# A change to a kernel

A Trainium2 kernel in raw Bass. Each change is traced through the code before it is run; then its result is given, and at the end why.

## The inputs

From the reference program:

~~~python
kernel_name = 'mk_cond_seq_d4_seqx_r4_8f9353'
~~~

The reference program's inputs, by name, type and shape:

~~~text
x: float32 [8, 512, 256]
cond_2048: float32 [8, 512]
itok_S_0_1023: int32 [512]
mask_BxSx1_fk1: float32 [8, 512, 1]
mask_BxS_ff1: float32 [8, 512]
L0_cond_ln_w: float32 [256]
L0_cond_ln_b: float32 [256]
L0_cond_Wq: float32 [256, 256]
L0_cond_bq: float32 [256]
L0_cond_Wk: float32 [256, 256]
L0_cond_bk: float32 [256]
L0_cond_Wv: float32 [256, 256]
L0_cond_bv: float32 [256]
L0_cond_W_emb: float32 [512, 512]
L0_cond_b_emb: float32 [512]
L0_cond_ln2_w: float32 [256]
L0_cond_ln2_b: float32 [256]
L0_cond_W_out: float32 [256, 256]
L0_cond_b_out: float32 [256]
L1_cond_ln_g: float32 [256]
L1_cond_ln_b: float32 [256]
L1_cond_ada_w: float32 [768, 512]
L1_cond_ada_b: float32 [768]
L1_cond_in_proj_w: float32 [1024, 256]
L1_cond_conv_w: float32 [512, 4]
L1_cond_conv_b: float32 [512]
L1_cond_x_proj_w: float32 [96, 512]
L1_cond_dt_proj_w: float32 [512, 64]
L1_cond_dt_proj_b: float32 [512]
L1_cond_A_log: float32 [512, 16]
L1_cond_D_param: float32 [512]
L1_cond_out_proj_w: float32 [256, 512]
L2_cond_norm_w: float32 [256]
L2_cond_norm_b: float32 [256]
L2_cond_q_w: float32 [256, 256]
L2_cond_q_b: float32 [256]
L2_cond_k_w: float32 [256, 256]
L2_cond_k_b: float32 [256]
L2_cond_v_w: float32 [256, 256]
L2_cond_v_b: float32 [256]
L2_cond_emb_w: float32 [512, 512]
L2_cond_emb_b: float32 [512]
L2_cond_sb_norm_w: float32 [256]
L2_cond_sb_norm_b: float32 [256]
L2_cond_out_w: float32 [256, 256]
L2_cond_out_b: float32 [256]
L3_cond_W_ada: float32 [512, 768]
L3_cond_b_ada: float32 [768]
L3_cond_gamma: float32 [256]
L3_cond_beta: float32 [256]
L3_cond_W_in: float32 [256, 1024]
L3_cond_conv_w: float32 [512, 1, 4]
L3_cond_conv_b: float32 [512]
L3_cond_W_xp: float32 [512, 96]
L3_cond_W_dt: float32 [64, 512]
L3_cond_b_dt: float32 [512]
L3_cond_A_log: float32 [512, 16]
L3_cond_D_param: float32 [512]
L3_cond_W_out: float32 [512, 256]
~~~

## The kernel

This version passes the check below. Parts that the changes do not touch are left out, as marked.

~~~python
from contextlib import ExitStack
import numpy as np
import concourse.bass as bass
from concourse import mybir
F32 = mybir.dt.float32
I32 = mybir.dt.int32
BF16 = mybir.dt.bfloat16
ALU = mybir.AluOpType
ACT = mybir.ActivationFunctionType
AX = mybir.AxisListType
P = 128
B, T, D = 8, 512, 256
TB = T // P
DH = D // P
# ... lines 15 to 18 left out
H2 = 16
W2 = D // H2
DI = 512
JB = DI // P
# ... lines 23 to 27 left out
MASKED = 1000000.0
VEC_LAYOUT = {}
# ... lines 30 to 50 left out
        self.eng, self.sem, self.per, self.base, self.n = eng, sem, per, b * per, 0
# ... lines 52 to 69 left out
def setup_block(nc, io, keep):
    with ExitStack() as ctx:
        sb = lambda name, shape: ctx.enter_context(nc.sbuf_tensor(name, shape, F32))
        sems = Semaphores(nc, ctx)
        sem = lambda name: sems(name)
# ... lines 75 to 81 left out
        ps = ctx.enter_context(nc.psum_tensor("su_ps", [P, 4, 2 * DH * B], F32))
        ps_gate = ctx.enter_context(nc.psum_tensor("su_ps_gate", [P, 2, D], F32))
        vecs, rows, ident, ones, eps, coef = (keep[k] for k in ("vecs", "rows", "ident", "ones", "eps", "coef"))
# ... lines 85 to 87 left out
        with nc.Block("setup") as block:
# ... lines 89 to 111 left out
            def _(pe):
# ... lines 113 to 115 left out
                for l, name in enumerate(STYLE):
                    for part in range(2 * DH):
                        first = part if name in ("L0", "L2") else (part + DH) % (2 * DH)
# ... lines 119 to 131 left out
            def _(dve):
# ... lines 133 to 135 left out
                for l, name in enumerate(STYLE):
                    two = "2" if name in ("L0", "L2") else ""
                    bias = vecs[:, VEC_LAYOUT[name + "_scale_b"][0]:VEC_LAYOUT[name + "_scale_b"][0] + DH]
# ... lines 139 to 156 left out
def linear_attention(nc, io, keep):
    with ExitStack() as ctx:
        sb = lambda name, shape: ctx.enter_context(nc.sbuf_tensor("l0_" + name, shape, F32))
        sems = Semaphores(nc, ctx)
        sem = lambda name: sems("l0_" + name)
        pb = lambda name: ctx.enter_context(nc.psum_tensor("l0_" + name, [P, 2, T], F32))
        vecs, rows, ident, ones, eps, coef = (keep[k] for k in ("vecs", "rows", "ident", "ones", "eps", "coef"))
# ... lines 164 to 167 left out
        mask_add = sb("mask_add", [1, 2, T])
# ... lines 169 to 172 left out
        stats, moments, rstd = sb("stats", [P, TB, 6]), sb("moments", [P, TB, 2]), sb("rstd", [P, TB])
        stats2, moments2, rstd2 = sb("stats2", [P, TB, 6]), sb("moments2", [P, TB, 2]), sb("rstd2", [P, TB])
# ... lines 175 to 187 left out
        moments_ok, rstd_ok, xn_ok, xn_tr, xnT_ok, madd_ok = (
            sem("moments"), sem("rstd"), sem("xn"), sem("xn_tr"), sem("xnT"), sem("madd"))
        q_mm, k_mm, v_mm, q_sub, q_exp, q_ok, kmax_ok, kexp_ok, k_tr, ktok_ok, v_ok, rks_ok = (
            sem("q_mm"), sem("k_mm"), sem("v_mm"), sem("q_sub"), sem("q_exp"), sem("q_ok"), sem("kmax"), sem("kexp"),
            sem("k_tr"), sem("ktok"), sem("v_ok"), sem("rks"))
        att_mm, att_ok, q_tr, qT_ok, y_mm, m2_ok, rstd2_ok, yn_ok, yn_tr, hT_ok, o_mm, res_ok, a_steps, v_steps = (
            sem("att_mm"), sem("att_ok"), sem("q_tr"), sem("qT_ok"), sem("y_mm"), sem("m2"), sem("rstd2"), sem("yn"),
            sem("yn_tr"), sem("hT"), sem("o_mm"), sem("res"), sem("a_steps"), sem("v_steps"))
# ... lines 196 to 199 left out
        with nc.Block("layer0") as block:
# ... lines 201 to 289 left out
            def _(act):
                act.sem_inc(hT_ok, 1)
                act.wait_ge(w_in, 32)
                with act.Fori(0, B // 2) as pair:
                    for p in range(2):
# ... lines 295 to 300 left out
                        for h in range(DH):
                            last = act.activation(xnT[:, h, :], ps_t[:, h, :], ACT.Identity, scale=vec(vecs, "L0_ln_w")[:, h:h + 1],
                                                  bias=vec(vecs, "L0_ln_b")[:, h:h + 1])
# ... lines 304 to 323 left out
                        for h in range(DH):
                            last = act.activation(hT[:, h, :], ps_t[:, h, :], ACT.Silu, scale=coef[:, 0, 0, h, bass.ds(b, 1)],
                                                  bias=coef[:, 0, 1, h, bass.ds(b, 1)])
# ... lines 327 to 329 left out
            def _(pe):
                pe.wait_ge(w_in, 32)
                with pe.Fori(0, B // 2) as pair:
                    for p in range(2):
# ... lines 334 to 346 left out
                        def project(dst, src, weight, bias):
                            for t in range(TB):
                                for k in range(DH):
                                    pe.matmul(dst[:, t, :], src[:, k, t * P:(t + 1) * P], weight[:, k, :], start=(k == 0), stop=False)
                                last = pe.matmul(dst[:, t, :], ones[0:1, 0:P], bias, start=False, stop=True)
                            return last
# ... lines 353 to 402 left out
def mamba(nc, io, keep, layer, src, dst, gathered):
# ... lines 404 to 406 left out
    with ExitStack() as ctx:
        sb = lambda name, shape, dt=F32: ctx.enter_context(nc.sbuf_tensor(pre + name, shape, dt))
        sems = Semaphores(nc, ctx)
        sem = lambda name: sems(pre + name)
        vecs, ident, eps, coef = (keep[k] for k in ("vecs", "ident", "eps", "coef"))
# ... lines 412 to 415 left out
        stats, moments, rstd = sb("stats", [P, TB, 6]), sb("moments", [P, TB, 2]), sb("rstd", [P, TB])
# ... lines 417 to 441 left out
        ps_y = ctx.enter_context(nc.psum_tensor(pre + "ps_y", [P, JB, T], F32))
        ps_dbu = ctx.enter_context(nc.psum_tensor(pre + "ps_dbu", [P, DBU_RING, T], F32))
        misc = ctx.enter_context(nc.psum_tensor(pre + "misc", [P, T], F32))
        w_ld, a_exp_ok, pad_ok, x_ld, idx_ld, idx_ok = sem("w_ld"), sem("a_exp"), sem("pad"), sem("x_ld"), sem("idx_ld"), sem("idx_ok")
        mom_ok, rstd_ok, xn_ok, xn_tr, mod_ok = sem("mom"), sem("rstd"), sem("xn"), sem("xn_tr"), sem("mod")
# ... lines 447 to 453 left out
        y_ok, yg_ok, out_mm, og_ok, res_ld, res_ok, stored, y_st, yr_ld = (
# ... lines 455 to 459 left out
        def first(b):
            return isinstance(b, int) and b == 0
        def early(b):
            return isinstance(b, int) and b < 2
# ... lines 464 to 470 left out
        with nc.Block(f"layer{layer}") as block:
# ... lines 472 to 535 left out
            def _(act):
                act.activation(a_neg[:], vec(vecs, L + "_A_log"), ACT.Exp).then_inc(a_exp_ok, 1)
                act.wait_ge(a_ok, 1)
                def ln_rstd(b):
                    chain = Chain(act, prep_a, 2, b)
                    act.wait_ge(mom_ok, b + 1)
                    chain.link(act.activation(rstd[:], moments[:, :, 1], ACT.Ln, bias=eps[:]))
                    act.activation(rstd[:], rstd[:], ACT.Exp, scale=-0.5).then_inc(rstd_ok, 1)
                    return chain
                def mod(b, half):
                    act.wait_ge(xn_tr, b * DH + half + 1)
                    act.activation(modT[:, half, :], misc[:], ACT.Identity, scale=coef[:, li, 0, half, bass.ds(b, 1)],
                                   bias=coef[:, li, 1, half, bass.ds(b, 1)]).then_inc(mod_ok, 1)
# ... lines 549 to 609 left out
            def _(dve):
# ... lines 611 to 616 left out
                def ln_stats(b):
                    dve.wait_ge(x_ld, (b + 1) * 16 * x_loads)
                    for t in range(TB):
                        last = dve.bn_stats(stats[:, t, :], x_in[:, t, :])
                    last.then_inc(prep_v, 1)
                    dve.wait_ge(prep_v, b * PREP_V + 1)
                    dve.sem_inc(passed_v, 1)
                    for t in range(TB):
                        last = dve.bn_aggr(moments[:, t, :], stats[:, t, :])
                    last.then_inc(mom_ok, 1)
                def ln_apply(b):
                    dve.wait_ge(rstd_ok, b + 1)
                    for t in range(TB):
                        last = dve.tensor_scalar(x_in[:, t, :], x_in[:, t, :], moments[:, t, 0:1], rstd[:, t:t + 1], ALU.subtract, ALU.mult)
                    last.then_inc(xn_ok, 1)
# ... lines 632 to 696 left out
            def _(pool):
                pool.sem_inc(hc_ok, CREDIT)
                pool.sem_inc(res_ok, CREDIT)
                if gathered:
                    pool.wait_ge(idx_ld, 32)
                def gather_x(b):
                    if not first(b):
                        pool.wait_ge(xn_tr, b * DH)
                        pool.sem_inc(passed_p, 1)
                        pool.tensor_scalar(idx_x[:], idx_x[:], float(T), None, ALU.add).then_inc(idx_ok, 1)
                        pool.wait_ge(idx_ok, b)
                        pool.sem_inc(passed_p, 1)
                    for t in range(TB):
                        pool.indirect_dma_start(x_in[:, t, :], None, src[:, :], bass.IndirectOffsetOnAxis(ap=idx_x[:, t:t + 1], axis=0)).then_inc(x_ld, 16)
                def silu_gate(b, p):
                    pool.wait_ge(u_ok, b * 2 + 2)
                    for j in range(JB):
                        pool.wait_ge(y_ok, b * JB + j + 1)
                        pool.tensor_tensor(y[:, j, :], y[:, j, :], z[:, p, j, :], ALU.mult).then_inc(yg_ok, 1)
                def residual(b, tp):
# ... lines 717 to 719 left out
                    pool.tensor_tensor(res[:, 2 * tp:2 * tp + 2, :], res[:, 2 * tp:2 * tp + 2, :], og[:, tp, :, :], ALU.add).then_inc(res_ok, 1)
                def gather_y(b, p):
                    pool.wait_ge(y_st, b * OUT_PARTS * 16 + OUT_PARTS * 16 + 16)
                    pool.wait_ge(res_ok, b + CREDIT)
                    pool.sem_inc(passed_p, 1)
                    for t in range(TB):
                        pool.indirect_dma_start(y_rows[:, t, :], None, y_dram[p], bass.IndirectOffsetOnAxis(ap=idx[:, t:t + 1], axis=0)).then_inc(yr_ld, 16)
                def residual_rows(b):
                    pool.wait_ge(yr_ld, (b + 1) * 16 * TB)
                    pool.wait_ge(res_ld, b * 16 + 16)
                    pool.tensor_tensor(res[:], res[:], y_rows[:], ALU.add).then_inc(res_ok, 1)
                def body(b, p, has_post, has_prep):
                    for s in range(UNITS):
# ... lines 733 to 744 left out
                        pool.tensor_tensor(hc[:, s % HC_RING, :], h[:, s % H_RING, :], c_all[:, (n // C_GROUP) % 2, n % C_GROUP, :], ALU.mult).then_inc(hc_ok, 1)
# ... lines 746 to 756 left out
            def _(pe):
                pe.wait_ge(w_ld, 16 * 5)
                pe.sem_inc(dbu_ok, CREDIT)
                pe.sem_inc(sum_ok, CREDIT)
                pe.sem_inc(out_mm, 1)
                def xn_half(b, half, after_post):
                    pe.wait_ge(xn_ok, b + 1)
                    if half:
                        pe.wait_ge(mod_ok, b * DH + 1)
                    elif after_post:
                        pe.wait_ge(og_ok, b * OUT_PARTS - OUT_PARTS)
                    elif not first(b):
                        pe.wait_ge(duT_ok, b * TB)
                    for t in range(TB):
                        last = pe.transpose(misc[:, t * P:(t + 1) * P], x_in[:, t, half * P:(half + 1) * P], ident[:])
                    last.then_inc(xn_tr, 1)
# ... lines 773 to 793 left out
                def dt_proj(b, p, j):
# ... lines 795 to 798 left out
                    pe.matmul(misc[:], w_dt[:, j * P:(j + 1) * P], x_dbl[0:R, p, :], start=True, stop=True).then_inc(dt_mm, 1)
# ... lines 800 to 828 left out
                def add_unit(b, s, has_post):
                    n, j = s // JB, s % JB
                    if n == 0 and has_post:
                        pe.wait_ge(y_ok, b * JB - JB + j + 1)
                    pe.wait_ge(hc_ok, b * UNITS + s + 1 + CREDIT)
                    pe.matmul(ps_y[:, j, :], ident[:], hc[:, s % HC_RING, :], start=(n == 0), stop=(n == N - 1), skip_group_check=True).then_inc(sum_ok, 1)
                LAG = 3
                def body(b, p, has_post, has_prep):
                    for s in range(UNITS):
# ... lines 838 to 841 left out
                        for t in range(TB):
                            last = pe.transpose(ps_dbu[:, dbu_slot(s), t * P:(t + 1) * P], dub[:, n % 2, t, j * P:(j + 1) * P], ident[:])
                        last.then_inc(dbu_ok, 1)
                        if s >= LAG:
                            add_unit(b, s - LAG, has_post)
                        if has_post and s in (6, 10):
                            out_proj(b - 1, (s - 6) // 4)
                        if has_prep:
                            prep_step(s, b + 1, 1 - p, has_post)
                    for s in range(UNITS - LAG, UNITS):
                        add_unit(b, s, has_post)
                for s in range(UNITS):
                    prep_step(s, 0, 0, False)
                batches(pe, body)
                for tp in range(OUT_PARTS):
                    out_proj(B - 1, tp)
        sems.clear(f"layer{layer}_clear")
# ... lines 859 to 864 stand in the diff
MASK_AT = len(Q_PARTS) * W2
MAX_AT = MASK_AT + 3
STACK = MAX_AT + 3
HALF_USES = PAIRS * TB // 2
def softmax_attention(nc, io, keep):
    with ExitStack() as ctx:
        sb = lambda name, shape, dt=F32: ctx.enter_context(nc.sbuf_tensor("l2_" + name, shape, dt))
        sems = Semaphores(nc, ctx)
        sem = lambda name: sems("l2_" + name)
        vecs, rows, ident, ones, eps, coef = (keep[k] for k in ("vecs", "rows", "ident", "ones", "eps", "coef"))
# ... lines 875 to 896 stand in the diff
        ps_y = ctx.enter_context(nc.psum_tensor("l2_ps_y", [P, T], F32))
        misc = ctx.enter_context(nc.psum_tensor("l2_misc", [P, T], F32))
        w_ld, fill_ok, mask_ok, mask_p1, mask_p2, mask_p3, mask_st = (
            sem("w_ld"), sem("fill"), sem("mask"), sem("mask_p1"), sem("mask_p2"), sem("mask_p3"), sem("mask_st"))
        x_ld, mom_ok, rstd_ok, xn_ok, xn_tr, xnT_ok = sem("x_ld"), sem("mom"), sem("rstd"), sem("xn"), sem("xn_tr"), sem("xnT")
# ... lines 902 to 910 stand in the diff
        st_ok, ln_a, ln_b, passed = sem("st"), sem("ln_a"), sem("ln_b"), sem("passed")
        OUT = TB // 2
        def row(name):
            r = ROWS.index(name)
# ... lines 915 to 921 stand in the diff
            return isinstance(b, int) and b < 2
        def batches(body):
            def one(eng):
                body(0, 0, False, True, True)
                with eng.Fori(0, 2) as two:
# ... lines 927 to 929 left out
                body(B - 2, (B - 2) % 2, True, True, False)
                body(B - 1, (B - 1) % 2, True, False, False)
            return one
        with nc.Block("layer2") as block:
            @block.sync
# ... lines 935 to 941 stand in the diff
                        sp.wait_ge(xn_tr, b * DH)
                    sp.dma_start(x_in[:], rows_of(io["x2"], b)).then_inc(x_ld, 16)
                def parts_out(b, p):
                    sp.wait_ge(p3_ok, b * 2 * DH + 2 * DH)
                    for i in range(2):
                        for a in range(3):
                            sp.dma_start(io["parts"][p, i, a, :, :].rearrange("(g p) t -> p g t", p=P), parts[:, i, a, :, :]).then_inc(parts_st, 16)
                def stack(b, p):
                    sp.wait_ge(parts_st, b * 96 + 96)
                    if not early(b):
                        sp.wait_ge(exp_ok, (b - 1) * PAIRS * TB + RING)
                    for i, (dst, order) in enumerate(((qs, Q_PARTS), (ks, K_PARTS))):
                        for s, a in enumerate(order):
                            sp.dma_start(dst[s * W2:(s + 1) * W2, p, :, :], io["parts"][p, i, a, :, :].rearrange("(h c) t -> c h t", c=W2)).then_inc(stack_ld, 16)
                    sp.dma_start(ks[MASK_AT:MASK_AT + 3, p, :, :], io["mask_parts"][bass.ds(b, 1), :, :].rearrange("b a t -> a b t").to_broadcast([3, H2, T])).then_inc(stack_ld, 16)
                def max_out(b, p, g):
                    sp.wait_ge(m3_ok, b * GROUPS + g + 1)
                    for a in range(3):
                        sp.dma_start(qs[MAX_AT + a:MAX_AT + a + 1, p, g * GH:(g + 1) * GH, :].rearrange("o h (t n) -> o (h t) n", n=P),
                                     m_parts[:, g, a, :]).then_inc(m_ld[g], 16)
# ... lines 962 to 964 left out
                def out(b):
                    sp.wait_ge(res_ok, b * OUT + OUT)
# ... lines 967 to 985 left out
                sp.wait_ge(mask_p3, 1)
                sp.dma_start(io["mask_parts"], mask_parts[:]).then_inc(mask_st, 16)
                sp.wait_ge(mask_st, 16)
                parts_out(0, 0)
                sp.wait_ge(fill_ok, 4)
# ... lines 991 to 997 left out
                sp.wait_ge(stored, 16 * B + 16)
            @block.gpsimd
            def _(pool):
                pool.memset(qs[MASK_AT:STACK, :, :, :], 1.0).then_inc(fill_ok, 1)
                pool.wait_ge(fill_ok, 1)
# ... lines 1003 to 1024 stand in the diff
                        last = dve.bn_stats(stats[:, t, :], x_in[:, t, :])
                    last.then_inc(st_ok, 1)
                    dve.wait_ge(st_ok, b + 1)
                    dve.sem_inc(passed, 1)
                    for t in range(TB):
                        last = dve.bn_aggr(moments[:, t, :], stats[:, t, :])
                    last.then_inc(mom_ok, 1)
                def ln_apply(b):
                    dve.wait_ge(rstd_ok, b + 1)
                    for t in range(TB):
                        last = dve.tensor_scalar(x_in[:, t, :], x_in[:, t, :], moments[:, t, 0:1], rstd[:, t:t + 1], ALU.subtract, ALU.mult)
                    last.then_inc(xn_ok, 1)
                def split(b, i, g):
# ... lines 1038 to 1048 stand in the diff
                    if not first(b):
                        dve.wait_ge(m_ld[g], b * 48)
# ... lines 1051 to 1061 stand in the diff
                    if u % (2 * TB) == 0 and not first(b):
# ... lines 1063 to 1084 stand in the diff
                    for t in range(TB):
                        last = dve.bn_aggr(moments2[:, t, :], stats2[:, t, :])
                    last.then_inc(mom2_ok, 1)
# ... lines 1088 to 1094 stand in the diff
                    dve.wait_ge(res_ld, b * 16 + 16)
                    dve.tensor_tensor(res[:, 2 * t:2 * t + 2, :], misc[:].rearrange("p (k d) -> p k d", d=D), res[:, 2 * t:2 * t + 2, :], ALU.add).then_inc(res_ok, 1)
                @batches
                def run(b, p, has_post, has_next, has_after):
                    n = 0
                    for i in range(2 * HALF_USES):
                        n += 1
                        if i < HALF_USES:
                            maximum(b, HALF_USES + i, n % RING)
                            n += 1
# ... lines 1105 to 1125 stand in the diff
                    ln_apply(b)
                    for i in range(2):
                        for g in range(DH):
                            split(b, i, g)
                stage_a(0)
                for u in range(HALF_USES):
                    maximum(0, u, u % RING)
                    if u == 10:
# ... lines 1134 to 1140 stand in the diff
                    result(B - 1, t)
            @block.scalar
            def _(act):
                act.wait_ge(w_ld, 48)
                act.wait_ge(fill_ok, 4)
                act.sem_inc(exp_ok, RING)
                def ln_rstd(b, mom, mom_sem, out, step, ok):
                    act.wait_ge(mom_sem, b + 1)
                    act.activation(out[:], mom[:, :, 1], ACT.Ln, bias=eps[:]).then_inc(step, 1)
                    act.wait_ge(step, b + 1)
                    act.activation(out[:], out[:], ACT.Exp, scale=-0.5).then_inc(ok, 1)
                def xnT_half(b, h):
                    act.wait_ge(xn_tr, b * DH + h + 1)
                    act.activation(xnT[:, h, :], misc[:], ACT.Identity, scale=vec(vecs, "L2_ln_w")[:, h:h + 1],
                                   bias=vec(vecs, "L2_ln_b")[:, h:h + 1]).then_inc(xnT_ok, 1)
                def first_part(b, i, g):
                    act.wait_ge(qk_mm, b * 2 * DH + i * DH + g + 1)
                    if i == 0 and g == 0 and not first(b):
                        act.wait_ge(parts_st, b * 96)
                    act.activation(parts[:, i, 0, g, :], misc[:], ACT.Identity, bias=vec(vecs, "L2_q_bias" if i == 0 else "L2_k_bias")[:, g:g + 1]).then_inc(p1_ok, 1)
# ... lines 1161 to 1167 stand in the diff
                    last.then_inc(v_ok, 1)
                def silu_half(b, h):
                    act.wait_ge(yn_tr, b * DH + h + 1)
                    act.activation(hT[:, h, :], misc[:], ACT.Silu, scale=coef[:, 2, 0, h, bass.ds(b, 1)],
                                   bias=coef[:, 2, 1, h, bass.ds(b, 1)]).then_inc(hT_ok, 1)
                @batches
                def run(b, p, has_post, has_next, has_after):
                    n = 0
# ... lines 1176 to 1195 stand in the diff
                        xnT_half(b, h)
                    for i in range(2):
                        for g in range(DH):
                            first_part(b, i, g)
                stage_a(0)
                for h in range(OUT):
                    v_part(0, 0, h)
                stage_a(1)
                run(act)
                ln_rstd(B - 1, moments2, mom2_ok, rstd2, ln_b, rstd2_ok)
                for h in range(DH):
                    silu_half(B - 1, h)
            @block.tensor
            def _(pe):
                pe.wait_ge(w_ld, 48)
                pe.wait_ge(fill_ok, 4)
                reader = [None]
                def take(ok, value):
                    if reader[0]:
                        pe.wait_ge(*reader[0])
                    reader[0] = (ok, value)
                def xn_half(b, h):
                    pe.wait_ge(xn_ok, b + 1)
                    take(xnT_ok, b * DH + h + 1)
                    for t in range(TB):
                        last = pe.transpose(misc[:, t * P:(t + 1) * P], x_in[:, t, h * P:(h + 1) * P], ident[:])
                    last.then_inc(xn_tr, 1)
                def project(b, i, g):
                    pe.wait_ge(xnT_ok, b * DH + DH)
                    take(rest_ok, b * 2 * DH + i * DH + g + 1)
                    weight = wq if i == 0 else wk
                    for k in range(DH):
                        last = pe.matmul(misc[:], weight[:, k, g * P:(g + 1) * P], xnT[:, k, :], start=(k == 0), stop=(k == DH - 1))
                    last.then_inc(qk_mm, 1)
                def tokens(src, weight, bias, h):
                    for t in (2 * h, 2 * h + 1):
                        o = misc[:, (t % 2) * D:(t % 2 + 1) * D]
                        for k in range(DH):
                            pe.matmul(o, src[:, k, t * P:(t + 1) * P], weight[:, k, :], start=(k == 0), stop=False)
                        last = pe.matmul(o, ones[0:1, 0:P], row(bias), start=False, stop=True)
                    return last
                def v_rows(b, h):
                    take(v_ok, b * OUT + h + 1)
                    tokens(xnT, wv, "L2_bv", h).then_inc(v_mm, 1)
                def max_rows(b, g):
                    pe.wait_ge(smax_ok, b * PAIRS * TB + (g + 1) * 2 * TB + RING)
                    take(mr_ok, b * GROUPS + g + 1)
                    pe.transpose(misc[0:GH * TB, 0:P], q_max[:, g, :, :].rearrange("p h t -> p (h t)"), ident[:]).then_inc(m_tr, 1)
                def yn_half(b, p, h):
# ... lines 1245 to 1266 stand in the diff
                        pe.wait_ge(stack_ld, (b + 1) * 16 * 13)
                    for i in range(2):
                        hd = 2 * pair + i
                        last = pe.matmul(ring[:, slot, i, :], qs[0:MAX_AT, p, hd, t * P:(t + 1) * P], ks[0:MAX_AT, p, hd, :], start=True, stop=True)
                    last.then_inc(s_mm, 1)
                def exp_scores(b, p, u, slot):
                    pair, t = u // TB, u % TB
                    if u % (2 * TB) == 0:
                        pe.wait_ge(m_ld[pair // 2], b * 48 + 48)
                    for i in range(2):
                        hd = 2 * pair + i
                        last = pe.matmul(ring[:, slot, i, :], ks[:, p, hd, t * P:(t + 1) * P], qs[:, p, hd, :], start=True, stop=True)
                    last.then_inc(exp_mm, 1)
                @batches
                def run(b, p, has_post, has_next, has_after):
                    U = PAIRS * TB
                    uses = []
                    def slot_free(n):
                        if n >= RING:
                            pe.wait_ge(*uses[n - RING])
# ... lines 1287 to 1294 stand in the diff
                        uses.append((exp_ok, b * U + i + 1 + RING))
                        if i < HALF_USES or has_next:
                            bb, u = (b, HALF_USES + i) if i < HALF_USES else (b + 1, i - HALF_USES)
# ... lines 1298 to 1319 stand in the diff
                        xn_half(b, h)
                    for i in range(2):
                        for g in range(DH):
                            project(b, i, g)
                stage_a(0)
                for h in range(OUT):
                    v_rows(0, h)
                for u in range(HALF_USES):
                    if u >= RING:
                        pe.wait_ge(smax_ok, u + 1)
                    max_scores(0, 0, u, u % RING)
                    if u == 9:
# ... lines 1332 to 1338 stand in the diff
                    project_out(B - 1, h)
        sems.clear("layer2_clear")
def build(nc, io):
    with ExitStack() as ctx:
        sb = lambda name, shape: ctx.enter_context(nc.sbuf_tensor(name, shape, F32))
        keep = {
            "vecs": sb("vecs", [P, NVEC]),
            "rows": sb("rows", [1, len(ROWS) * D]),
            "ident": sb("ident", [P, P]),
# ... lines 1348 to 1350 left out
            "x1_stored": [ctx.enter_context(nc.semaphore(f"x1_stored_{p}")) for p in ("even", "odd")],
# ... lines 1352 to 1411 left out
def kernel(**inputs):
# ... lines 1413 to 1415 left out
    arrays, io = {}, {}
    for name, a in _layout(inputs).items():
        arrays[f"in_{name}"] = a
        io[name] = nc.dram_tensor(f"in_{name}", a.shape, mybir.dt.from_np(a.dtype), kind="ExternalInput").ap()
    io["out"] = nc.dram_tensor("out_0_dram", (B * T, D), F32, kind="ExternalOutput").ap()
    for name in ("x1", "x2", "x3"):
        io[name] = nc.dram_tensor(name + "_dram", (B * T, D), F32).ap()
    for name in ("y_even", "y_odd"):
        io[name] = nc.dram_tensor(name + "_dram", (T, D), F32).ap()
    io["parts"] = nc.dram_tensor("parts_dram", (2, 2, 3, D, T), BF16).ap()
    io["mask_parts"] = nc.dram_tensor("mask_parts_dram", (B, 3, T), BF16).ap()
    io["gates"] = nc.dram_tensor("gates_dram", (2, B, D), F32).ap()
    io["c_rows"] = nc.dram_tensor("c_rows_dram", (2, N, T), F32).ap()
# ... lines 1429 to 1431 left out
~~~

## The check

Each version is built for the chip and then run in the instruction-level simulator with its race detector on. The run must end, and the outputs must be finite and agree with the reference within bounds. A version can fail by a data race, a semaphore race, a deadlock, NaN or inf, wrong values, a read of memory that it has not written, or a refusal by the build. The simulator fills memory that was never written with NaN and refuses most reads of bytes that still belong to an earlier tile.

## Change 1, to the kernel above

~~~diff
--- before.py
+++ after.py
@@ -859,6 +859,8 @@
 PAIRS = H2 // 2
 GROUPS = 4
 GH = H2 // GROUPS
+GU = 2 * TB
+V_COLS = P // GH
 RING = 3
 Q_PARTS = (0, 0, 1, 1, 0, 2)
 K_PARTS = (0, 1, 0, 1, 2, 0)
@@ -875,22 +877,23 @@
         w = sb("w", [P, DH, 4 * D])
         wq, wk, wv, wo = (w[:, :, i * D:(i + 1) * D] for i in range(4))
         mask_t = sb("mask_t", [P, B, TB])
-        mask_all, mask_add = sb("mask_all", [B, T]), sb("mask_add", [B, T])
         mask_parts = sb("mask_parts", [B, 3, T], BF16)
         x_in = sb("x_in", [P, TB, D])
         xnT = sb("xnT", [P, DH, T])
         stats, moments, rstd = sb("stats", [P, TB, 6]), sb("moments", [P, TB, 2]), sb("rstd", [P, TB])
         stats2, moments2, rstd2 = sb("stats2", [P, TB, 6]), sb("moments2", [P, TB, 2]), sb("rstd2", [P, TB])
         parts = sb("parts", [P, 2, 3, DH, T], BF16)
-        rest = sb("rest", [P, 2, DH, T])
+        rest = sb("rest", [P, T])
         qs, ks = sb("qs", [STACK, 2, H2, T], BF16), sb("ks", [STACK, 2, H2, T], BF16)
-        v = sb("v", [P, 2, TB, H2, W2 + 1])
+        v = sb("v", [P, 2, TB, H2, V_COLS])
         q_max = sb("q_max", [P, GROUPS, GH, TB])
         m_parts = sb("m_parts", [GH * TB, GROUPS, 3, P], BF16)
-        m_rest = sb("m_rest", [GH * TB, GROUPS, P])
-        probs = sb("probs", [P, 2, 2, TB, T])
-        inv_sum = sb("inv_sum", [P, 2, TB])
-        y = sb("y", [P, 2, TB, D])
+        m_rest = sb("m_rest", [GH * TB, P])
+        probs = sb("probs", [P, 2 * GH // 2, 2, TB, T])
+        mask_all, mask_add = probs[0:B, 0, 0, 0, :], probs[0:B, 0, 0, 1, :]
+        yT = sb("yT", [P, T])
+        inv_sum = sb("inv_sum", [P, TB, GH])
+        y = sb("y", [P, TB, D])
         hT = sb("hT", [P, DH, T])
         res = sb("res", [P, TB, D])
         ring = ctx.enter_context(nc.psum_tensor("l2_ring", [P, RING, 2, T], F32))
@@ -902,9 +905,9 @@
         qk_mm, p1_ok, rest_ok, p2_ok, p3_ok, parts_st, stack_ld = (
             sem("qk_mm"), sem("p1"), sem("rest"), sem("p2"), sem("p3"), sem("parts_st"), sem("stack_ld"))
         v_mm, v_ok = sem("v_mm"), sem("v")
-        s_mm, smax_ok, m_tr, m1_ok, mr_ok, m2p_ok, m3_ok, exp_mm, exp_ok, pv_ok, y_ok, inv_ok = (
+        s_mm, smax_ok, m_tr, m1_ok, mr_ok, m2p_ok, m3_ok, exp_mm, exp_ok, pv_ok, yt_ok, y_tr, y_ok, inv_ok = (
             sem("s_mm"), sem("smax"), sem("m_tr"), sem("m1"), sem("mr"), sem("m2p"), sem("m3"), sem("exp_mm"), sem("exp"), sem("pv"),
-            sem("y"), sem("inv"))
+            sem("yt"), sem("y_tr"), sem("y"), sem("inv"))
         m_ld = [sem(f"m_ld{g}") for g in range(GROUPS)]
         st2_ok, mom2_ok, rstd2_ok, yn_ok, yn_tr, hT_ok, o_mm, res_ld, res_ok, stored = (
             sem("st2"), sem("mom2"), sem("rstd2"), sem("yn"), sem("yn_tr"), sem("hT"), sem("o_mm"), sem("res_ld"), sem("res"), sem("stored"))
@@ -915,7 +918,7 @@
             return rows[:, r * D:(r + 1) * D]
         def rows_of(ap, b):
             return ap[bass.ds(b * T, T), :].rearrange("(k p) d -> p k d", p=P)
-        y_bank = ps_y[:, 0:2 * TB * (W2 + 1)].rearrange("p (h t c) -> p h t c", h=2, c=W2 + 1)
+        y_tok = misc[:].rearrange("p (t h c) -> p t h c", h=GH, c=V_COLS)
         def first(b):
             return isinstance(b, int) and b == 0
         def early(b):
@@ -935,7 +938,7 @@
             def _(sp):
                 sp.dma_start(w[:], io["L2_w"]).then_inc(w_ld, 16)
                 sp.dma_start(mask_t[:], io["mask2_t"]).then_inc(w_ld, 16)
-                sp.dma_start(mask_all[:], io["mask2_k"]).then_inc(w_ld, 16)
+                sp.dma_start(mask_all, io["mask2_k"]).then_inc(w_ld, 16)
                 sp.sem_inc(stored, 16)
                 def load_x(b):
                     if not first(b):
@@ -1003,22 +1006,21 @@
                 pool.memset(ks[MASK_AT:STACK, :, :, :], -1.0).then_inc(fill_ok, 1)
                 for p in range(2):
                     pool.wait_ge(fill_ok, 2 + p)
-                    pool.memset(v[:, p, :, :, W2], 1.0).then_inc(fill_ok, 1)
+                    pool.memset(v[:, p, :, :, W2:V_COLS], 1.0).then_inc(fill_ok, 1)
             @block.vector
             def _(dve):
                 dve.sem_inc(smax_ok, RING)
-                dve.sem_inc(y_ok, 1)
                 dve.wait_ge(fill_ok, 4)
                 dve.wait_ge(w_ld, 48)
-                dve.tensor_scalar(mask_add[:], mask_all[:], 1.0, MASKED, ALU.subtract, ALU.mult).then_inc(mask_ok, 1)
+                dve.tensor_scalar(mask_add, mask_all, 1.0, MASKED, ALU.subtract, ALU.mult).then_inc(mask_ok, 1)
                 dve.wait_ge(mask_ok, 1)
-                dve.tensor_copy(mask_parts[:, 0, :], mask_add[:]).then_inc(mask_p1, 1)
+                dve.tensor_copy(mask_parts[:, 0, :], mask_add).then_inc(mask_p1, 1)
                 dve.wait_ge(mask_p1, 1)
-                dve.tensor_tensor(mask_add[:], mask_add[:], mask_parts[:, 0, :], ALU.subtract).then_inc(mask_ok, 1)
+                dve.tensor_tensor(mask_add, mask_add, mask_parts[:, 0, :], ALU.subtract).then_inc(mask_ok, 1)
                 dve.wait_ge(mask_ok, 2)
-                dve.tensor_copy(mask_parts[:, 1, :], mask_add[:]).then_inc(mask_p2, 1)
+                dve.tensor_copy(mask_parts[:, 1, :], mask_add).then_inc(mask_p2, 1)
                 dve.wait_ge(mask_p2, 1)
-                dve.tensor_tensor(mask_parts[:, 2, :], mask_add[:], mask_parts[:, 1, :], ALU.subtract).then_inc(mask_p3, 1)
+                dve.tensor_tensor(mask_parts[:, 2, :], mask_add, mask_parts[:, 1, :], ALU.subtract).then_inc(mask_p3, 1)
                 def ln_stats(b):
                     dve.wait_ge(x_ld, b * 16 + 16)
                     for t in range(TB):
@@ -1038,11 +1040,13 @@
                     n = b * 2 * DH + i * DH + g + 1
                     bias = vec(vecs, "L2_q_bias" if i == 0 else "L2_k_bias")[:, g:g + 1]
                     dve.wait_ge(p1_ok, n)
-                    dve.scalar_tensor_tensor(rest[:, i, g, :], misc[:], bias, parts[:, i, 0, g, :], ALU.add, ALU.subtract).then_inc(rest_ok, 1)
+                    if not (first(b) and i + g == 0):
+                        dve.wait_ge(p3_ok, n - 1)
+                    dve.scalar_tensor_tensor(rest[:], misc[:], bias, parts[:, i, 0, g, :], ALU.add, ALU.subtract).then_inc(rest_ok, 1)
                     dve.wait_ge(rest_ok, n)
-                    dve.tensor_copy(parts[:, i, 1, g, :], rest[:, i, g, :]).then_inc(p2_ok, 1)
+                    dve.tensor_copy(parts[:, i, 1, g, :], rest[:]).then_inc(p2_ok, 1)
                     dve.wait_ge(p2_ok, n)
-                    dve.tensor_tensor(parts[:, i, 2, g, :], rest[:, i, g, :], parts[:, i, 1, g, :], ALU.subtract).then_inc(p3_ok, 1)
+                    dve.tensor_tensor(parts[:, i, 2, g, :], rest[:], parts[:, i, 1, g, :], ALU.subtract).then_inc(p3_ok, 1)
                 def max_parts(b, g):
                     n = b * GROUPS + g + 1
                     dve.wait_ge(m_tr, n)
@@ -1051,11 +1055,13 @@
                     ps = misc[0:GH * TB, 0:P]
                     dve.tensor_copy(m_parts[:, g, 0, :], ps).then_inc(m1_ok, 1)
                     dve.wait_ge(m1_ok, n)
-                    dve.tensor_tensor(m_rest[:, g, :], ps, m_parts[:, g, 0, :], ALU.subtract).then_inc(mr_ok, 1)
+                    if not (first(b) and g == 0):
+                        dve.wait_ge(m3_ok, n - 1)
+                    dve.tensor_tensor(m_rest[:], ps, m_parts[:, g, 0, :], ALU.subtract).then_inc(mr_ok, 1)
                     dve.wait_ge(mr_ok, n)
-                    dve.tensor_copy(m_parts[:, g, 1, :], m_rest[:, g, :]).then_inc(m2p_ok, 1)
+                    dve.tensor_copy(m_parts[:, g, 1, :], m_rest[:]).then_inc(m2p_ok, 1)
                     dve.wait_ge(m2p_ok, n)
-                    dve.tensor_tensor(m_parts[:, g, 2, :], m_rest[:, g, :], m_parts[:, g, 1, :], ALU.subtract).then_inc(m3_ok, 1)
+                    dve.tensor_tensor(m_parts[:, g, 2, :], m_rest[:], m_parts[:, g, 1, :], ALU.subtract).then_inc(m3_ok, 1)
                 def maximum(b, u, slot):
                     pair, t = u // TB, u % TB
                     dve.wait_ge(s_mm, b * PAIRS * TB + u + 1)
@@ -1063,22 +1069,25 @@
                         dve.wait_ge(m_tr, (b - 1) * GROUPS + pair // 2 + 1)
                     i = 2 * (pair % 2)
                     dve.tensor_reduce(q_max[:, pair // 2, i:i + 2, t], ring[:, slot, :, :], AX.X, ALU.max).then_inc(smax_ok, 1)
-                def quotient(b, p, pair):
-                    n = b * PAIRS + pair + 1
-                    dve.wait_ge(pv_ok, n)
-                    if pair == 0 and not early(b):
-                        dve.wait_ge(yn_ok, b - 1)
-                    dve.reciprocal(inv_sum[:], y_bank[:, :, :, W2]).then_inc(inv_ok, 1)
+                def products_out(b, g):
+                    n = b * GROUPS + g
+                    dve.wait_ge(pv_ok, n + 1)
+                    if not (first(b) and g == 0):
+                        dve.wait_ge(y_tr, n)
+                    dve.tensor_copy(yT[:], ps_y[:]).then_inc(yt_ok, 1)
+                def quotient(b, p, g):
+                    n = b * GROUPS + g + 1
+                    dve.wait_ge(y_tr, n)
+                    if g == 0 and not first(b):
+                        dve.wait_ge(yn_tr, b * DH)
+                    dve.reciprocal(inv_sum[:], y_tok[:, :, :, W2]).then_inc(inv_ok, 1)
                     dve.wait_ge(inv_ok, n)
-                    for i in range(2):
-                        c = (2 * pair + i) * W2
-                        last = dve.tensor_tensor(y[:, p, :, c:c + W2], y_bank[:, i, :, 0:W2],
-                                                 inv_sum[:, i, :].unsqueeze(2).to_broadcast([P, TB, W2]), ALU.mult)
-                    last.then_inc(y_ok, 1)
+                    dve.tensor_tensor(y[:, :, g * GH * W2:(g + 1) * GH * W2].rearrange("p t (h c) -> p t h c", c=W2), y_tok[:, :, :, 0:W2],
+                                      inv_sum[:].unsqueeze(3).to_broadcast([P, TB, GH, W2]), ALU.mult).then_inc(y_ok, 1)
                 def ln2_stats(b, p):
-                    dve.wait_ge(y_ok, b * PAIRS + PAIRS + 1)
-                    for t in range(TB):
-                        last = dve.bn_stats(stats2[:, t, :], y[:, p, t, :])
+                    dve.wait_ge(y_ok, b * GROUPS + GROUPS)
+                    for t in range(TB):
+                        last = dve.bn_stats(stats2[:, t, :], y[:, t, :])
                     last.then_inc(st2_ok, 1)
                     dve.wait_ge(st2_ok, b + 1)
                     dve.sem_inc(passed, 1)
@@ -1088,7 +1097,7 @@
                 def ln2_apply(b, p):
                     dve.wait_ge(rstd2_ok, b + 1)
                     for t in range(TB):
-                        last = dve.tensor_scalar(y[:, p, t, :], y[:, p, t, :], moments2[:, t, 0:1], rstd2[:, t:t + 1], ALU.subtract, ALU.mult)
+                        last = dve.tensor_scalar(y[:, t, :], y[:, t, :], moments2[:, t, 0:1], rstd2[:, t:t + 1], ALU.subtract, ALU.mult)
                     last.then_inc(yn_ok, 1)
                 def result(b, t):
                     dve.wait_ge(o_mm, b * OUT + t + 1)
@@ -1105,21 +1114,23 @@
                         elif has_next:
                             maximum(b + 1, i - HALF_USES, n % RING)
                             n += 1
-                        if i % TB == 3 and i > TB: quotient(b, p, i // TB - 1)
+                        if i in (14, 22, 30): products_out(b, i // GU - 1)
+                        if i in (15, 23, 31): quotient(b, p, i // GU - 1)
                         if i == 2: max_parts(b, 1)
                         if has_post:
-                            if i == 3: quotient(b - 1, 1 - p, PAIRS - 1)
-                            if i == 4: ln2_stats(b - 1, 1 - p)
-                            if i == 6: ln2_apply(b - 1, 1 - p)
-                            if i in (13, 14): result(b - 1, i - 13)
+                            if i == 6: products_out(b - 1, GROUPS - 1)
+                            if i == 7: quotient(b - 1, 1 - p, GROUPS - 1)
+                            if i == 8: ln2_stats(b - 1, 1 - p)
+                            if i == 10: ln2_apply(b - 1, 1 - p)
                         if i == 10: max_parts(b, 2)
+                        if has_post and i in (16, 17): result(b - 1, i - 16)
                         if i == 18: max_parts(b, 3)
                         if has_after:
-                            if i == 10: ln_stats(b + 2)
-                            if i == 12: ln_apply(b + 2)
-                            if i in (20, 22): split(b + 2, 0, (i - 20) // 2)
-                            if i == 24: split(b + 2, 1, 0)
-                            if i == 28: split(b + 2, 1, 1)
+                            if i == 12: ln_stats(b + 2)
+                            if i == 15: ln_apply(b + 2)
+                            if i in (20, 21): split(b + 2, 0, i - 20)
+                            if i == 22: split(b + 2, 1, 0)
+                            if i == 24: split(b + 2, 1, 1)
                         if i == 26 and has_next: max_parts(b + 1, 0)
                 def stage_a(b):
                     ln_stats(b)
@@ -1134,7 +1145,8 @@
                         max_parts(0, 0)
                 stage_a(1)
                 run(dve)
-                quotient(B - 1, (B - 1) % 2, PAIRS - 1)
+                products_out(B - 1, GROUPS - 1)
+                quotient(B - 1, (B - 1) % 2, GROUPS - 1)
                 ln2_stats(B - 1, (B - 1) % 2)
                 ln2_apply(B - 1, (B - 1) % 2)
                 for t in range(OUT):
@@ -1161,7 +1173,7 @@
                 def v_part(b, p, h):
                     act.wait_ge(v_mm, b * OUT + h + 1)
                     if h == 0 and not early(b):
-                        act.wait_ge(pv_ok, (b - 1) * PAIRS)
+                        act.wait_ge(pv_ok, (b - 1) * GROUPS)
                     for t in (2 * h, 2 * h + 1):
                         last = act.activation(v[:, p, t, :, 0:W2], misc[:, (t % 2) * D:(t % 2 + 1) * D].rearrange("p (h c) -> p h c", c=W2), ACT.Copy,
                                               scale=mask_t[:, bass.ds(b, 1), t])
@@ -1176,20 +1188,20 @@
                     for i in range(2 * HALF_USES):
                         pair, t = i // TB, i % TB
                         act.wait_ge(exp_mm, b * PAIRS * TB + i + 1)
-                        if t == 0 and not (first(b) and pair < 2):
-                            act.wait_ge(pv_ok, b * PAIRS + pair - 1)
-                        act.activation(probs[:, pair % 2, :, t, :], ring[:, n % RING, :, :], ACT.Exp).then_inc(exp_ok, 1)
+                        if i % GU == 0 and not (first(b) and i < 2 * GU):
+                            act.wait_ge(pv_ok, b * GROUPS + i // GU - 1)
+                        act.activation(probs[:, pair % GH, :, t, :], ring[:, n % RING, :, :], ACT.Exp).then_inc(exp_ok, 1)
                         n += 2 if i < HALF_USES or has_next else 1
-                        if has_next and i in (4, 6): v_part(b + 1, 1 - p, (i - 4) // 2)
+                        if has_next and i in (4, 5): v_part(b + 1, 1 - p, i - 4)
                         if has_post:
-                            if i == 5: ln_rstd(b - 1, moments2, mom2_ok, rstd2, ln_b, rstd2_ok)
-                            if i in (9, 11): silu_half(b - 1, (i - 9) // 2)
+                            if i == 9: ln_rstd(b - 1, moments2, mom2_ok, rstd2, ln_b, rstd2_ok)
+                            if i in (13, 14): silu_half(b - 1, i - 13)
                         if has_after:
-                            if i == 11: ln_rstd(b + 2, moments, mom_ok, rstd, ln_a, rstd_ok)
-                            if i in (16, 17): xnT_half(b + 2, i - 16)
-                            if i in (19, 21): first_part(b + 2, 0, (i - 19) // 2)
-                            if i == 23: first_part(b + 2, 1, 0)
-                            if i == 27: first_part(b + 2, 1, 1)
+                            if i == 14: ln_rstd(b + 2, moments, mom_ok, rstd, ln_a, rstd_ok)
+                            if i in (18, 19): xnT_half(b + 2, i - 18)
+                            if i in (20, 21): first_part(b + 2, 0, i - 20)
+                            if i == 22: first_part(b + 2, 1, 0)
+                            if i == 24: first_part(b + 2, 1, 1)
                 def stage_a(b):
                     ln_rstd(b, moments, mom_ok, rstd, ln_a, rstd_ok)
                     for h in range(DH):
@@ -1245,22 +1257,29 @@
                     pe.wait_ge(yn_ok, b + 1)
                     take(hT_ok, b * DH + h + 1)
                     for t in range(TB):
-                        last = pe.transpose(misc[:, t * P:(t + 1) * P], y[:, p, t, h * P:(h + 1) * P], ident[:])
+                        last = pe.transpose(misc[:, t * P:(t + 1) * P], y[:, t, h * P:(h + 1) * P], ident[:])
                     last.then_inc(yn_tr, 1)
                 def project_out(b, h):
                     pe.wait_ge(hT_ok, b * DH + DH)
                     take(res_ok, b * OUT + h + 1)
                     tokens(hT, wo, "L2_b_out", h).then_inc(o_mm, 1)
-                def times_v(b, p, pair):
-                    pe.wait_ge(exp_ok, b * PAIRS * TB + (pair + 1) * TB + RING)
-                    pe.wait_ge(v_ok, b * OUT + OUT)
-                    pe.wait_ge(y_ok, b * PAIRS + pair + 1)
-                    for i in range(2):
-                        for t in range(TB):
-                            for m in range(TB):
-                                last = pe.matmul(y_bank[:, i, t, :], probs[:, pair % 2, i, m, t * P:(t + 1) * P], v[:, p, m, 2 * pair + i, :],
-                                                 start=(m == 0), stop=(m == TB - 1))
-                    last.then_inc(pv_ok, 1)
+                def times_v(b, p, g, m):
+                    if m == 0:
+                        pe.wait_ge(exp_ok, b * PAIRS * TB + (g + 1) * GU + RING)
+                        pe.wait_ge(v_ok, b * OUT + OUT)
+                        if not (first(b) and g == 0):
+                            pe.wait_ge(yt_ok, b * GROUPS + g)
+                    for i in range(GH):
+                        last = pe.matmul(ps_y[i * V_COLS:(i + 1) * V_COLS, :], v[:, p, m, g * GH + i, :], probs[:, (2 * g + i // 2) % GH, i % 2, m, :],
+                                         start=(m == 0), stop=(m == TB - 1))
+                    if m == TB - 1:
+                        last.then_inc(pv_ok, 1)
+                def turn(b, g):
+                    pe.wait_ge(yt_ok, b * GROUPS + g + 1)
+                    take(y_ok, b * GROUPS + g + 1)
+                    for t in range(TB):
+                        last = pe.transpose(misc[:, t * P:(t + 1) * P], yT[:, t * P:(t + 1) * P], ident[:])
+                    last.then_inc(y_tr, 1)
                 def max_scores(b, p, u, slot):
                     pair, t = u // TB, u % TB
                     if u == 0:
@@ -1287,8 +1306,8 @@
                         else:
                             pe.wait_ge(exp_ok, b * U + RING)
                             pe.wait_ge(smax_ok, b * U + HALF_USES + RING)
-                    if has_after and not first(b):
-                        reader[0] = (rest_ok, b * 2 * DH + 4 * DH)
+                    if not first(b):
+                        reader[0] = (y_ok, b * GROUPS - 1)
                     for i in range(U):
                         slot_free(len(uses))
                         exp_scores(b, p, i, len(uses) % RING)
@@ -1298,22 +1317,22 @@
                             slot_free(len(uses))
                             max_scores(bb, p if i < HALF_USES else 1 - p, u, len(uses) % RING)
                             uses.append((smax_ok, bb * U + u + 1 + RING))
-                        if i % TB == 1:
-                            if i > TB:
-                                times_v(b, p, i // TB - 1)
-                            elif has_post:
-                                times_v(b - 1, 1 - p, PAIRS - 1)
+                        if has_post and 2 <= i < 2 + TB: times_v(b - 1, 1 - p, GROUPS - 1, i - 2)
+                        if i >= GU and 2 <= i % GU < 2 + TB: times_v(b, p, i // GU - 1, i % GU - 2)
                         if i == 1: max_rows(b, 1)
-                        if has_next and i in (3, 5): v_rows(b + 1, (i - 3) // 2)
-                        if has_post and i in (8, 10): yn_half(b - 1, 1 - p, (i - 8) // 2)
+                        if has_next and i in (3, 4): v_rows(b + 1, i - 3)
+                        if has_post and i == 6: turn(b - 1, GROUPS - 1)
                         if i == 9: max_rows(b, 2)
-                        if has_post and i in (12, 13): project_out(b - 1, i - 12)
-                        if has_after and i in (15, 16): xn_half(b + 2, i - 15)
+                        if has_post and i in (12, 13): yn_half(b - 1, 1 - p, i - 12)
+                        if i in (14, 22, 30): turn(b, i // GU - 1)
+                        if has_post and i in (15, 16): project_out(b - 1, i - 15)
+                        if has_after and i == 17: xn_half(b + 2, 0)
                         if i == 17: max_rows(b, 3)
                         if has_after:
-                            if i in (18, 20): project(b + 2, 0, (i - 18) // 2)
-                            if i == 22: project(b + 2, 1, 0)
-                            if i == 26: project(b + 2, 1, 1)
+                            if i == 18: xn_half(b + 2, 1)
+                            if i in (19, 20): project(b + 2, 0, i - 19)
+                            if i == 21: project(b + 2, 1, 0)
+                            if i == 23: project(b + 2, 1, 1)
                         if has_next and i == 25: max_rows(b + 1, 0)
                 def stage_a(b):
                     for h in range(DH):
@@ -1332,7 +1351,9 @@
                         max_rows(0, 0)
                 stage_a(1)
                 run(pe)
-                times_v(B - 1, (B - 1) % 2, PAIRS - 1)
+                for m in range(TB):
+                    times_v(B - 1, (B - 1) % 2, GROUPS - 1, m)
+                turn(B - 1, GROUPS - 1)
                 for h in range(DH):
                     yn_half(B - 1, (B - 1) % 2, h)
                 for h in range(OUT):
~~~

### Trace

1. The diff, hunk by hunk.
- Constants: `GU = 8`, `V_COLS = 32`.
- Buffers: `rest`, `m_rest` and `y` lose a dimension; `v` grows to 32 columns a head; `probs` becomes [P, 4, 2, 4, 512]; `mask_all`/`mask_add` become views of `probs`; `yT` is new.
- Semaphores: `yt_ok` and `y_tr` are new.
- `y_tok`, a view of `misc`, replaces `y_bank`, a view of `ps_y`.
- Sync and gpsimd: the mask load takes a view; the ones fill covers columns 16 to 31.
- Vector: new waits in `split` and `max_parts`; `products_out` and the new `quotient`; events moved to other steps.
- Scalar: `pv_ok` counted per group; events moved.
- Tensor: `times_v` per group and m; `turn`; reader reset to `(y_ok, b * GROUPS - 1)`; events moved.

2. Space. Per-partition bytes of the layer: w 8192, mask_t 128, mask_parts 3072, x_in 4096, xnT 4096, statistics 288, parts 12288, rest 2048, qs and ks 65536, v 16384, q_max 256, m_parts 3072, m_rest 512, probs 65536, yT 2048, inv_sum 64, y, hT and res 12288. The sum is 199904. The usable space is about 208 KiB, which leaves about 12,900 for `keep`. The lengths of `ROWS` and `VEC_LAYOUT` are left out, so the total cannot be formed. PSUM stays at 6 + 1 + 1 = 8 banks.

3. Mask views. Are bytes of `probs[0:B, 0, 0, 0:2, :]` overwritten by an Exp before the mask chain ends? Sync waits `mask_p3`, stores, waits `mask_st`, and only then stacks. `max_scores` at u = 0 waits `stack_ld`, and the first Exp waits `exp_mm`, which follows it on the tensor queue. Closed by `sp.wait_ge(mask_p3, 1)`.

4. `times_v`. Operands: stationary `v[:, p, m, head, :]` is [128, 32], moving is [128, 512], output is 32 partitions at 0, 32, 64 or 96. The Trainium skill's TensorE page allows a column tile at each of those starts. Four groups are open at once in one bank; does one `start` wipe another? The PSUM page states that the clear covers bank x written quadrant, and each i owns one quadrant. Closed. Whether the group check accepts the interleaving without `skip_group_check` is not shown. All 32 columns of `v` are written, 16 by the scalar engine and 16 by the fill.

5. `probs` slots. Group g uses slots (2g) % 4 and (2g + 1) % 4. The scalar engine at i = 8, b = 1 waits `pv_ok` >= 4, which means group 3 of batch 0, the previous user of slots 2 and 3. At i = 16 it needs 5, group 0 of batch 1. Correct.

6. `ps_y`, `yT`, `y`. `times_v` waits `yt_ok >= 4b + g`, so the copy out is finished. `products_out` waits `y_tr >= n`, so `yT` was read. `quotient` at g = 0 waits `yn_tr >= 2b`, so the single `y` is free. `inv_sum` is rewritten after a turn whose `take` chain passed the preceding `y_ok`. All close.

7. `rest` and `m_rest`. `p3_ok >= n - 1` and `m3_ok >= n - 1` name the last read of the shared buffer. The calls run in count order (max_parts 1, 2, 3, then 0 of the next batch). Closed.

8. Reader at body start. The last `misc` user of a body is `turn(b-1, 2)` at i = 30, giving `y_ok` 4(b-1) + 3 = 4b - 1. Matches the reset line.

9. Pacing rules for deadlock. The tensor engine at step i issues `exp_scores(i)`, `max_scores`, then events. The scalar engine at step i first executes `act.wait_ge(exp_mm, b * PAIRS * TB + i + 1)`, then Exp, then events. So a tensor event of step k may rely on scalar events of step k or less; a scalar event of step k + 1 sits behind `exp_scores(k + 1)`, which the tensor queue issues only after its step k events. Likewise a tensor event at k may rely on vector events of step k or less.

10. Events through step 16. Turn at 6 needs the `products_out` of vector 6, which needs `times_v` at 5: fine. Quotient 7, statistics 8, `ln_rstd` scalar 9, apply 10, `yn_half` 12: fine. `yn_half` at 13 waits `hT_ok` from scalar 13; turn at 14 waits scalar 14 and vector 14: fine. `project_out` at 15 waits the quotient at vector 15, and at 16 the result at vector 16: fine. The body of sync's run is left out, so its order is not judged.

11. Step 17, body 0 (`has_after` is true, b = 0). The tensor engine runs `if has_after and i == 17: xn_half(b + 2, 0)`. Its `take(xnT_ok, b * DH + h + 1)` is called with batch 2, so the reader becomes `(xnT_ok, 5)`. In body 0 there is no `project_out`, and the preceding reader is the turn at 14, released by vector 15. `xn_ok` for batch 2 comes from vector 15, fed by scalar 14. So the transposes are issued.

12. Still in step 17, the next line is `if i == 17: max_rows(b, 3)`. It calls `take(mr_ok, ...)`, and `take` does `pe.wait_ge(*reader[0])`, here `xnT_ok >= 5`. Who supplies the fifth increment? The two `stage_a` calls supply 2 + 2 = 4. The fifth is `xnT_half(2, 0)`, now under `if i in (18, 19): xnT_half(b + 2, i - 18)` on the scalar engine.

13. Can scalar step 18 be reached? It starts with `exp_mm >= 19`. The tensor engine has issued `exp_scores` 0 to 17, so `exp_mm` tops out at 18: each call increments once, and no initial credit is printed for that semaphore. `exp_scores(18)` stands behind the blocked `max_rows(0, 3)` on the same queue. The scalar queue cannot pass its own wait to reach `xnT_half`. The cycle is tensor waits scalar, scalar waits tensor.

14. Does the old schedule show the same cycle? It had `xn_half` at 15 and 16, `xnT_half` at 16 and 17, and `max_rows` 3 at 17: tensor 16 needed scalar 16, and tensor 17 needed scalar 17. Both satisfy step 9. The new placement pairs tensor 17 with scalar 18, one step over.

15. Among the remaining places: tensor 18 (`xn_half` 1) waits `mr_ok` from vector 18; project at 19 needs scalar 19; project 20 needs vector 20; turn at 22 needs vector 22 both for `yt_ok` and for `rest_ok`; project at 23 needs vector 23; `max_rows` at 25 needs vector 24. These would hold.

16. Weighing. No visible access is unordered, and values look consistent. The wait cycle at step 17 of the first body depends on no timing, so it occurs on every schedule. The unseen limits of steps 2 and 4 are only possible faults. The forecast is a deadlock between the tensor and scalar queues on `xnT_ok` and `exp_mm`.

Verdict before the run: it deadlocks (chance of passing: 4 in 100).

### Result

The version deadlocked.

~~~text
DeadlockException: Deadlock detected!
simulate(): machine quiescent with 22 timeline(s) still parked — deadlock:
  core 0 I-10283: parked on SemWait { wait: SyncWait { sync_type: semaphore, id: 232, ant_name: Some("l2_exp_mm"), wait_mode: sem_ge_imm, wait_value: Some(19), wait_reg: None }, receive_overhead_ns: 8 }
  core 0 I-11395: parked on SemWait { wait: SyncWait { sync_type: semaphore, id: 215, ant_name: Some("l2_xnT"), wait_mode: sem_ge_imm, wait_value: Some(5), wait_reg: None }, receive_overhead_ns: 29 }
[cut]
~~~

## Trying a fix

Steps 11 to 13: `l2_xnT` 5 and `l2_exp_mm` 19; `xnT_half` must start at 17. Same slip in body 1: tensor 4 needs scalar 4's `v_ok`, which needs `pv_ok` 4 from `times_v` at tensor 5. Both `v` events must move to 5 and 6.

~~~diff
--- before.py
+++ after.py
@@ -1193,5 +1193,5 @@
                         act.activation(probs[:, pair % GH, :, t, :], ring[:, n % RING, :, :], ACT.Exp).then_inc(exp_ok, 1)
                         n += 2 if i < HALF_USES or has_next else 1
-                        if has_next and i in (4, 5): v_part(b + 1, 1 - p, i - 4)
+                        if has_next and i in (5, 6): v_part(b + 1, 1 - p, i - 5)
                         if has_post:
                             if i == 9: ln_rstd(b - 1, moments2, mom2_ok, rstd2, ln_b, rstd2_ok)
@@ -1199,5 +1199,5 @@
                         if has_after:
                             if i == 14: ln_rstd(b + 2, moments, mom_ok, rstd, ln_a, rstd_ok)
-                            if i in (18, 19): xnT_half(b + 2, i - 18)
+                            if i in (17, 18): xnT_half(b + 2, i - 17)
                             if i in (20, 21): first_part(b + 2, 0, i - 20)
                             if i == 22: first_part(b + 2, 1, 0)
@@ -1321,5 +1321,5 @@
                         if i >= GU and 2 <= i % GU < 2 + TB: times_v(b, p, i // GU - 1, i % GU - 2)
                         if i == 1: max_rows(b, 1)
-                        if has_next and i in (3, 4): v_rows(b + 1, i - 3)
+                        if has_next and i in (5, 6): v_rows(b + 1, i - 5)
                         if has_post and i == 6: turn(b - 1, GROUPS - 1)
                         if i == 9: max_rows(b, 2)
~~~

Tensor 17 now needs only scalar 17. The last `times_v` at tensor 5 precedes `v_rows` there, so scalar 5 can pass its `pv_ok` wait; tensor 6 needs scalar 5 for `v_rows` and scalar 6 for `turn`. Buffers and counts stay the same. The left-out sync order is the main risk, since `result` now falls at vector 16 and 17, and a race or wrong value later in the layer may still show. Chance of passing: 82 in 100.

The patched version passed the check.

The run confirms that the three moves together remove the deadlock; the move for the one cycle and the moves for the other were not tested apart, and the patched version was not run on a chip. The patch cures the fault, giving up only the earlier places of the `v` events. Neither "must" holds: `xn_half` could move to 18 and 19 instead, and the `v` events could sit later. "needs only scalar 17" is false: `xn_half` at 17 also waits `xn_ok` from vector 15.

## Why change 1 failed

The rule comes from the code: each queue is in order, and a tensor event of step k may wait only on scalar events of step k or less. A scalar event may in turn wait only on a tensor event that the tensor queue reaches without that scalar event. The first half decides step 17 of body 0.

The second half decides the other cycle: the second `v_rows`, at tensor 4, waits for the first `v_part`, and so holds back the last `times_v`, at tensor 5, for which that `v_part` waits. With the second `v_rows` behind that `times_v`, the `v_part` at scalar 4 would close no cycle, since the ring lets the tensor queue reach step 5 once the Exp of scalar 4 is done. Before the change one `times_v` call at step 1 finished that batch, ahead of `v_rows` at 3 and 5 and `v_part` at 4 and 6, and `xn_half` at 15 and 16 was paired with `xnT_half` at 16 and 17.

A chip would hang too: the cycle depends on no timing, and the Trainium skill's page on hangs names unsatisfiable semaphore waits as a cause.

The trace in hindsight. The forecast was right, and steps 11 to 13 decided it. Step 1 has a slip without effect: `rest` loses two dimensions, not one.

Step 16 weighs one wait cycle only, but the printed code holds a second certain one. Step 10's "Events through step 16" passes over `v_rows` and the `pv_ok` wait inside `v_part`. No run showed that cycle by itself: the failing run stopped in body 0, and the patch mended both.

That the patched version passed with the same buffers and matmul groups settles the space and group-check doubts of steps 2 and 4, and the doubt of step 10 about the order of sync's run. Those of steps 2 and 10 rested on left-out lines.

To carry over. When events are moved between steps of interleaved in-order queues, check for every moved event, and for waits hidden in helpers such as `take` or `v_part`, that no queue needs an event of another queue that itself needs, directly or through others, a later event of the first.
